# A change to a kernel

A Trainium2 kernel in raw Bass. Each change is traced through the code before it is run; then its result is given, and at the end why.

## The inputs

From the reference program:

~~~python
kernel_name = 'mk_conv_attn_hybrid_d2_conv_nchw128_12ba79'
~~~

The reference program's inputs, by name, type and shape:

~~~text
x: float32 [4, 128, 64, 64]
L0_conv_norm_w: float32 [128]
L0_conv_norm_b: float32 [128]
L0_conv_Wq: float32 [128, 128]
L0_conv_bq: float32 [128]
L0_conv_Wk: float32 [128, 128]
L0_conv_bk: float32 [128]
L0_conv_Wv: float32 [128, 128]
L0_conv_bv: float32 [128]
L0_conv_Wo: float32 [128, 128]
L0_conv_bo: float32 [128]
L1_attn_Wq: float32 [128, 128]
L1_attn_bq: float32 [128]
L1_attn_Wk: float32 [128, 128]
L1_attn_bk: float32 [128]
L1_attn_Wv: float32 [128, 128]
L1_attn_bv: float32 [128]
L1_ffn_router_w: float32 [128, 8]
L1_ffn_router_b: float32 [8]
L1_ffn_expert_w: float32 [8, 128, 128]
L1_ffn_expert_b: float32 [8, 128]
~~~

## The kernel

This version passes the check below. Parts that the changes do not touch are left out, as marked.

~~~python
import concourse.bass as bass
from concourse import mybir
from contextlib import ExitStack
def conv_attn_hybrid_kernel(nc, x, norm_w, norm_b, wq, bq, wk, bk, wv, bv_rows, wo, bo,
                            l1_wqT, l1_bq, l1_wkvT, l1_bkv_rows, router_w, router_b_rows,
                            expert_w, expert_b9, c_ident, c_center, c_mean, c_group, c_sel, c_lower,
                            c_edges, out):
    fp32, bf16, fp16, i32 = mybir.dt.float32, mybir.dt.bfloat16, mybir.dt.float16, mybir.dt.int32
    ALU = mybir.AluOpType
    ACT = mybir.ActivationFunctionType
    AX = mybir.AxisListType
    B, C, N = x.shape
    P = 128
    T = 512
    NCH = N // T
    NALL = B * NCH
    KT = N // P
    KG = 1024
    NG = N // KG
    SLOTS = (T // P) * NG
    HQ = 256
# ... lines 22 to 28 left out
    WR = 8
    E = router_w.shape[1]
    GPARTS = 3
    GROW = 32
# ... lines 33 to 35 left out
    XHAT_MAX = float(4 * N) ** 0.5
    TOP = 32768.0
    PTOP = 16384.0
    RSQRT_SEED = float(0x5F3759DF)
# ... lines 40 to 46 left out
    with ctx:
        def sb(name, shape, dt=fp32):
            return ctx.enter_context(nc.sbuf_tensor(name, shape, dt))
        def pb(name, shape):
            return ctx.enter_context(nc.psum_tensor(name, shape, fp32))
        def sem(name):
            return ctx.enter_context(nc.semaphore(name))
        ident = sb("ident", [P, P])
# ... lines 55 to 60 left out
        edges = sb("edges", [P, 2, 4])
        wq_s, wk_s, wvo_s = (sb(n, [P, P]) for n in ("wq_s", "wk_s", "wvo_s"))
        wq1_s = sb("wq1_s", [P, P])
        wkv1_s = sb("wkv1_s", [P, 2 * P])
        cols = sb("cols", [P, 6])
        gw_c, gb_c, bq_c, bk_c, bo_c, bq1_c = (cols[:, i:i + 1] for i in range(6))
        bkv1_s = sb("bkv1_s", [P, 2 * P])
        rw_s = sb("rw_s", [P, E])
        rb_s = sb("rb_s", [P, E])
        ew_s = sb("ew_s", [P, E, P])
# ... lines 71 to 74 left out
        qh, ql = (sb(n, [P, 2, T], fp16) for n in ("qh", "ql"))
# ... lines 76 to 96 left out
        ipw = sb("ipw", [P, 3])
        sc, nsc, vsc = (sb(n, [P, 1]) for n in ("sc", "nsc", "vsc"))
        tt = sb("tt", [P, 2, T])
        xt = [sb(f"xt{k}", [P, T]) for k in range(2)]
        y = sb("y", [P, T])
# ... lines 102 to 110 stand in the diff
        lg, ex, em, gt = (sb(n, [P, 4, E]) for n in ("lg", "ex", "em", "gt"))
        gt4, gr = (sb(n, [P, 4, GPARTS + 1, E]) for n in ("gt4", "gr"))
        lm, es, er = (sb(n, [P, 4]) for n in ("lm", "es", "er"))
        rank = sb("rank", [P, 4, E])
        gparts = sb("gparts", [P, 4, P], bf16)
        gT = sb("gT", [P, T], bf16)
        zg = sb("zg", [P, 2, T])
        osb = zg[:, 1, :]
        ob = sb("ob", [P, T])
        waste = sb("waste", [P, T], bf16)
        above, equal = (y[:, i * 4 * E * E:(i + 1) * 4 * E * E].rearrange("p (a n) -> p a n", a=4) for i in range(2))
        psS = pb("psS", [P, 2, KG])
        psO = pb("psO", [P, T])
        ps0 = pb("ps0", [P, T])
        ps1 = pb("ps1", [P, T])
        ps2 = pb("ps2", [P, T])
        early_loaded, consts_loaded = sem("early_loaded"), sem("consts_loaded")
        consts_made, consts_cast = sem("consts_made"), sem("consts_cast")
        x_loaded = [sem(f"x_loaded{t}") for t in range(NCH)]
        residual_loaded = sem("residual_loaded")
        wv_turned, wvo_made = sem("wv_turned"), sem("wvo_made")
        setup_step, abs_made, bounds_made, bounds_turned, bounds_shared = (
            sem(n) for n in ("setup_step", "abs_made", "bounds_made", "bounds_turned", "bounds_shared"))
        prep_step, group_summed, h_ready = sem("prep_step"), sem("group_summed"), sem("h_ready")
        k_made, k_high, k_low = sem("k_made"), sem("k_high"), sem("k_low")
        q_made, q_high, q_low = sem("q_made"), sem("q_high"), sem("q_low")
        v_made, v_high, v_low = sem("v_made"), sem("v_high"), sem("v_low")
        scores_ready, max_taken, max_joined, parts_scaled, probs_made = (
            sem(n) for n in ("scores_ready", "max_taken", "max_joined", "parts_scaled", "probs_made"))
        total_made, inverse_made, weights_made = sem("total_made"), sem("inverse_made"), sem("weights_made")
        high_split, low_split = sem("high_split"), sem("low_split")
        turned = [sem(f"turned{i}") for i in range(RH)]
        pv_done, heads_copied, layer0_out = (sem(n) for n in ("pv_done", "heads_copied", "layer0_out"))
        tokens_turned, summed, mean_made, squared, rsqrt_step = (
            [sem(f"{n}{k}") for k in range(2)] for n in
# ... lines 146 to 156 stand in the diff
            sem(n) for n in ("gates_turned", "gates_stored", "gate_spread", "gated", "expert_done",
                             "result_ready", "stored"))
        block = ctx.enter_context(nc.Block())
        early = [(cols[:, i:i + 1], a) for i, a in enumerate((norm_w, norm_b, bq, bk, bo))]
        early = [(ident[:, :], c_ident), (wv_s, wv), (wo_s, wo), (bv_s, bv_rows), (wq_s[:, :], wq), (wk_s[:, :], wk)] + early
        early += [(group[:, :], c_group)]
        late = [(dst[:, :], src) for dst, src in (
            (cols[:, 5:6], l1_bq), (lower, c_lower), (wq1_s, l1_wqT), (wkv1_s, l1_wkvT), (bkv1_s, l1_bkv_rows),
            (rw_s, router_w), (rb_s, router_b_rows))]
        late += [(self32, c_sel), (eb_rest, expert_b9), (edges[:, :, :].rearrange("p a n -> p (a n)"), c_edges),
                 (y[:, 0:P], c_center), (ew_s[:, :, :], expert_w.rearrange("e d c -> d e c"))]
        EARLY, CONSTS = 16 * len(early), 16 * len(late)
        def first_slot(n):
            return LEAD + SLOTS * n
        def side_slot(n):
            return first_slot(n) + SIDE_START - SLOTS
        SCORE_AT = {first_slot(n) + i: (n, i) for n in range(NALL) for i in range(SLOTS)}
        KEY_AT = {first_slot(NCH * b) - KEY_LEAD + g: (b, g) for b in range(B) for g in range(NG)}
        QUERY_AT = {max(0, first_slot(n) - QUERY_LEAD): n for n in range(NALL)}
        QUERY_LOW_AT = {slot + 1: n for slot, n in QUERY_AT.items()}
        VALUE_AT = {first_slot(NCH * b) + VALUE_SLOT + 2 * g: (b, g) for b in range(B) for g in range(NG)}
# ... lines 178 to 189 stand in the diff
        STEPS.update({f"spread{e}": (4, e) for e in range(E)})
# ... lines 191 to 201 stand in the diff
        CLOSER[LAST - 2].update({f"spread{e}": (4, (e + 2) // 2 if e else 0) for e in range(E)})
        CLOSER[LAST - 2].update({f"expert{e}": (4, min((e + 3) // 2, 4)) for e in range(E)})
        CLOSER[LAST - 1].update({f"spread{e}": (3, 5 + e) for e in range(E)})
        CLOSER[LAST - 1].update({f"expert{e}": (3, 6 + e) for e in range(E)})
        CLOSER[LAST].update({f"spread{e}": (2 + (14 + e) // SLOTS, (14 + e) % SLOTS) for e in range(E)})
        CLOSER[LAST].update({f"expert{e}": (2 + (15 + e) // SLOTS, (15 + e) % SLOTS) for e in range(E)})
        DUE = {}
        for m in range(NALL):
# ... lines 210 to 212 left out
        END = side_slot(NALL + 2) + 7
        LOAD_AT = {first_slot(NCH * (b - 1) + t) + (-4 if t else 8): (b, t) for b in range(1, B) for t in range(NCH)}
        STAT_AT = {first_slot(NCH * (b - 1) + t) + (STAT_SLOT if t else 12): (b, t) for b in range(1, B) for t in range(NCH)}
        GROUP_AT = {first_slot(NCH * b - 1) + GROUP_SLOT: b for b in range(1, B)}
        NORM_AT = {first_slot(NCH * b - 1) + NORM_SLOT + t: (b, t) for b in range(1, B) for t in range(NCH)}
        TOTAL_AT = {slot: (SLOTS * n + i) // NG for slot, (n, i) in SCORE_AT.items() if i % NG == NG - 1}
        RING = [("group", 0)]
        for slot in range(END):
# ... lines 221 to 231 left out
        def ring_slot(m, i):
            return ((NB + 2) * (m // NCH) + 2 * (m % NCH) + i) % WR
        def t1_of(m):
            return t1[:, m % 2, :] if m < LAST else h[:, 0:T]
        def gate_bank(m):
            return ps2 if m < LAST - 1 else psS[:, m % 2, 0:T]
        @block.sync
        def _(sp):
            def load_x(b, t):
# ... lines 241 to 243 left out
                tile = slice(t * T, (t + 1) * T)
                sp.dma_start(h[:, tile], x[bass.ds(b, 1), :, tile].rearrange("a c n -> (a c) n")).then_inc(x_loaded[t], 16)
            def load_residual(n):
                if n >= 2:
                    sp.wait_ge(t1_ready, n - 1)
                c = n % NCH
                sp.dma_start(tt[:, n % 2, :], x[bass.ds(n // NCH, 1), :, c * T:(c + 1) * T].rearrange("a c n -> (a c) n")
                             ).then_inc(residual_loaded, 16)
            def store(m):
                sp.wait_ge(result_ready, m + 1)
                c = m % NCH
                sp.dma_start(out[bass.ds(m // NCH, 1), :, c * T:(c + 1) * T].rearrange("a c n -> (a c) n"),
# ... lines 256 to 267 left out
            for dst, src in late:
                sp.dma_start(dst, src).then_inc(consts_loaded, 16)
# ... lines 270 to 281 left out
            sp.wait_ge(stored, 16 * NALL)
        def rsqrt_seed(eng, s, step, base, k):
            eng.tensor_scalar(s[1].bitcast(i32), s[0].bitcast(i32), 1, None, ALU.logical_shift_right).then_inc(step, 1)
            eng.wait_ge(step, base + k + 1)
            eng.tensor_scalar(s[3].bitcast(i32), s[1].bitcast(i32), -1.0, RSQRT_SEED, ALU.mult, ALU.add).then_inc(step, 1)
            eng.tensor_scalar(s[0], s[0], -0.5, None, ALU.mult).then_inc(step, 1)
            return k + 3
        def rsqrt_newton(eng, s, step, base, k, halves):
            for _ in range(3):
# ... lines 291 to 295 left out
                eng.tensor_tensor(s[1], s[2], halves, ALU.add).then_inc(step, 1)
# ... lines 297 to 301 left out
        def _(pool):
# ... lines 303 to 307 left out
            def residual(m):
                pool.wait_ge(heads_copied, m + 1)
                pool.wait_ge(residual_loaded, 16 * (m + 1))
                nc.gpsimd.tensor_tensor(tt[:, m % 2, :], osb, tt[:, m % 2, :], ALU.add).then_inc(layer0_out, 1)
            def join_sums(t):
# ... lines 313 to 317 left out
                nc.gpsimd.tensor_tensor(prod[:, p, 0:2], prod[:, p, 0:2], prod[:, p, 2:4], ALU.add).then_inc(total_made, 1)
                pool.wait_ge(total_made, 3 * t + 2)
                nc.gpsimd.tensor_tensor(total[:, p:p + 1], prod[:, p, 0:1], prod[:, p, 1:2], ALU.add).then_inc(total_made, 1)
# ... lines 321 to 325 left out
            def ln_mean(k, m):
                pool.wait_ge(summed[k], m + 1)
                nc.gpsimd.tensor_scalar(nmean[k][:, :], tsum[k][:, :], -1.0 / C, None, ALU.mult).then_inc(mean_made[k], 1)
            def ln_rsqrt(k, m):
                pool.wait_ge(squared[k], m + 1)
# ... lines 331 to 333 left out
                var, square, half, scale = (rsm[k][:, i, :] for i in range(4))
                nc.gpsimd.tensor_scalar(var, tsq[k][:, :], 1.0 / C, LN_EPS, ALU.mult, ALU.add).then_inc(step, 1)
                pool.wait_ge(step, base + 1)
                nc.gpsimd.tensor_tensor(scale, var, exponent[:, :], ALU.pow).then_inc(step, 1)
                nc.gpsimd.tensor_scalar(half, var, -0.5, None, ALU.mult).then_inc(step, 1)
                pool.wait_ge(step, base + 3)
                nc.gpsimd.tensor_tensor(square, scale, scale, ALU.mult).then_inc(step, 1)
                pool.wait_ge(step, base + 4)
                nc.gpsimd.tensor_tensor(square, square, half, ALU.mult).then_inc(step, 1)
                pool.wait_ge(step, base + 5)
                nc.gpsimd.tensor_tensor(square, square, halves[:, :], ALU.add).then_inc(step, 1)
                pool.wait_ge(step, base + 6)
                nc.gpsimd.tensor_tensor(scale, scale, square, ALU.mult).then_inc(step, 1)
# ... lines 347 to 357 stand in the diff
                pool.wait_ge(compared, m + 1)
                nc.gpsimd.tensor_tensor(equal[:, :, :], equal[:, :, :],
                                        lower[:, :].unsqueeze(1).to_broadcast([P, 4, E * E]), ALU.mult).then_inc(tie_step, 1)
                pool.wait_ge(tie_step, m + 1)
                nc.gpsimd.tensor_tensor(above[:, :, :], above[:, :, :], equal[:, :, :], ALU.add).then_inc(tied, 1)
            def gate_parts(m):
# ... lines 364 to 366 left out
                part = [gparts[:, :, :].rearrange("p a (r n) -> p a r n", n=GROW)[:, :, :, q * E:(q + 1) * E]
                        for q in range(GPARTS)]
                nc.gpsimd.tensor_tensor(gt4[:, :, GPARTS, :], gt4[:, :, 0, :],
                                        rsm[1][:, 3, :].unsqueeze(2).to_broadcast([P, 4, E]), ALU.mult).then_inc(part_step, 1)
                pool.wait_ge(part_step, 4 * m + 1)
                nc.gpsimd.tensor_copy(part[0], gt4[:, :, :, :]).then_inc(part_step, 1)
                pool.wait_ge(part_step, 4 * m + 2)
                nc.gpsimd.tensor_tensor(gr[:, :, :, :], gt4[:, :, :, :], part[0], ALU.subtract).then_inc(part_step, 1)
                pool.wait_ge(part_step, 4 * m + 3)
                nc.gpsimd.tensor_copy(part[1], gr[:, :, :, :]).then_inc(part_step, 1)
                pool.wait_ge(part_step, 4 * m + 4)
                nc.gpsimd.tensor_tensor(part[2], gr[:, :, :, :], part[1], ALU.subtract).then_inc(parted, 1)
            def side(due):
                for m in due.get("residual", []):
                    residual(m)
                for m in due.get("turn0", []):
# ... lines 383 to 389 stand in the diff
                for m in due.get("norm1", []):
                    ln_rsqrt(1, m)
                for m in due.get("compare", []):
                    break_ties(m)
# ... lines 394 to 405 left out
        def _(act):
            for dst, src in early:
                act.dma_start(dst, src).then_inc(early_loaded, 16)
            act.wait_ge(early_loaded, EARLY)
            nc.scalar.activation(cabs, cols[:, 0:4], ACT.Abs).then_inc(abs_made, 1)
            for i, src in enumerate((wq_s, wk_s)):
                nc.scalar.activation(wabs[:, i, :], src[:, :], ACT.Abs).then_inc(abs_made, 1)
# ... lines 413 to 416 left out
            nc.scalar.activation(sel[GROWS:GROWS + E * GPARTS, :, :].rearrange("p a n -> p (a n)"), self32, ACT.Copy).then_inc(consts_cast, 1)
            nc.scalar.activation(identb[:, :], ident[:, :], ACT.Copy).then_inc(consts_cast, 1)
            act.wait_ge(setup_step, WEIGHT_STEPS)
            def normalise(b, t):
                if t == 0:
                    act.wait_ge(prep_step, PREP_STEPS * b + PREP_STEPS)
                tile = h[:, t * T:(t + 1) * T]
                nc.scalar.activation(tile, tile, ACT.Identity, bias=gsm[:, 6:7], scale=gsm[:, 5:6]).then_inc(h_ready, 1)
            def key_high(b, g):
                i = NG * b + g
                act.wait_ge(k_made, i + 1)
                nc.scalar.activation(kh[:, g * KG:(g + 1) * KG], bank("keys", i), ACT.Identity, bias=bk_c).then_inc(k_high, 1)
            def query_high(n):
                act.wait_ge(q_made, n + 1)
                nc.scalar.activation(qh[:, n % 2, :], ps1[:, :], ACT.Identity, bias=bq_c).then_inc(q_high, 1)
            def value_high(b, g):
                i = NG * b + g
                act.wait_ge(v_made, i + 1)
                nc.scalar.activation(vh[:, 8 * g:8 * g + 8, :], bank("values", i).rearrange("p (a n) -> p a n", a=8),
                                     ACT.Copy).then_inc(v_high, 1)
            def part_scales(n, i):
                t = (SLOTS * n + i) // NG
                act.wait_ge(max_joined, t + 1)
                nc.scalar.activation(rescale[:, t % 2, :], nb[:, t % 2, :], ACT.Exp, scale=-1.0,
                                     bias=nbm[:, t % 2:t % 2 + 1]).then_inc(parts_scaled, 1)
            def exponentiate(n, i):
# ... lines 443 to 447 left out
                nc.scalar.activation(probs[:, k % RP, :], bank("scores", k), ACT.Exp, scale=sc[:, :],
                                     bias=nb[:, t % 2, g:g + 1],
                                     accum_out=rowsum[:, t % 2, g:g + 1]).then_inc(probs_made, 1)
            def split_high(n, i):
# ... lines 452 to 457 left out
                nc.scalar.activation(split[:, k % RH, 0, :], probs[:, k % RP, :], ACT.Copy,
                                     scale=weight[:, t % 2, g:g + 1]).then_inc(high_split, 1)
            def copy_heads(n):
# ... lines 461 to 463 left out
                nc.scalar.activation(osb, psO[:, :], ACT.Identity, scale=vsc[:, :], bias=bo_c).then_inc(heads_copied, 1)
            def ln_sums(k, m):
                act.wait_ge(tokens_turned[k], m + 1)
                if m and k == 0:
                    act.wait_ge(scaled, m)
                if m and k == 1:
                    act.wait_ge(squared[1], m)
                for u in range(4):
                    part = slice(u * P, (u + 1) * P)
                    last = nc.scalar.activation(xt[k][:, part], ps0[:, part], ACT.Copy, accum_out=tsum[k][:, u:u + 1])
                last.then_inc(summed[k], 1)
            def ln_squares(k, m, dst):
                act.wait_ge(mean_made[k], m + 1)
                if k == 1 and m:
                    act.wait_ge(squared[1], m)
                    act.wait_ge(rsqrt_step[1], RSQRT_STEPS * (m - 1) + 1)
                for u in range(4):
                    part = slice(u * P, (u + 1) * P)
                    last = nc.scalar.activation(dst[:, part], xt[k][:, part], ACT.Square, bias=nmean[k][:, u:u + 1],
                                                accum_out=tsq[k][:, u:u + 1])
# ... lines 484 to 519 stand in the diff
                    act.wait_ge(gate_spread, E * m)
                nc.scalar.activation(gT[:, :], gate_bank(m)[:, 0:T // 2].bitcast(bf16), ACT.Copy).then_inc(gates_stored, 1)
            def side(due):
                for m in due.get("turn0", []):
                    ln_sums(0, m)
                for m in due.get("squares0", []):
                    ln_squares(0, m, y)
                for m in due.get("scale0", []):
# ... lines 528 to 541 stand in the diff
                    store_gates(m)
            for t in range(NCH):
                normalise(0, t)
            for slot in range(END):
                if slot - DELAY in SCORE_AT:
# ... lines 547 to 560 left out
                if slot in CENTRE_AT:
                    store_centred(CENTRE_AT[slot])
# ... lines 563 to 567 left out
        def _(dve):
            v = nc.vector
            def setup():
# ... lines 571 to 577 left out
                link(v.tensor_copy(wv_t, ps0[:, 0:P]))
# ... lines 579 to 581 left out
                link(v.tensor_copy(wvo_s[:, :], ps0[:, P:2 * P]))
                link(v.tensor_tensor(bo_c, bo_c, ps1[:, 1:2], ALU.add))
                dve.wait_ge(abs_made, 1)
                link(v.scalar_tensor_tensor(most, cabs[:, 0:1], XHAT_MAX, cabs[:, 1:2], ALU.mult, ALU.add))
                tile_statistics(0, 4)
                dve.wait_ge(bounds_made, 1)
                link(v.tensor_tensor(bound[:, 0:2], ps0[:, 0:2], cabs[:, 2:4], ALU.add))
                link(v.tensor_copy(bound[:, 2:3], ps0[:, 2:3]))
                tile_statistics(0, 5)
                dve.wait_ge(bounds_turned, 1)
                link(v.tensor_reduce(amr, ps0[0:3, 0:P], AX.X, ALU.max))
                link(v.tensor_scalar(amd, ident[0:3, 0:3], amr, None, ALU.mult))
                tile_statistics(0, 6)
                dve.wait_ge(bounds_shared, 1)
                link(v.tensor_scalar(ag, ps0[:, 0:3], 1e-15, 1.0 / TOP, ALU.max, ALU.mult))
# ... lines 597 to 599 left out
                link(v.tensor_scalar(sc[:, :], ipw[:, 0:1], ipw[:, 1:2], float(C) ** -0.5, ALU.mult, ALU.mult))
# ... lines 601 to 631 left out
            def tile_statistics(b, t):
                dve.wait_ge(x_loaded[t], 16 * (b + 1))
                v.bn_stats(bstats[:, t, :], h[:, t * T:(t + 1) * T]).then_inc(prep_step, 1)
            def channel_statistics(b):
# ... lines 636 to 639 left out
                v.scalar_tensor_tensor(chst[:, 1:2], chst[:, 0:1], chst[:, 0:1], chst[:, 1:2], ALU.mult,
                                       ALU.add).then_inc(prep_step, 1)
# ... lines 642 to 644 left out
            def group_norm(b):
# ... lines 646 to 649 left out
                link(v.tensor_scalar(s[0], s[4], -1.0, GN_EPS, ALU.mult, ALU.add))
# ... lines 651 to 657 left out
            def key_low(b, g):
# ... lines 659 to 661 left out
                v.scalar_tensor_tensor(kl[:, tile], bank("keys", i), bk_c, kh[:, tile], ALU.add,
                                       ALU.subtract).then_inc(k_low, 1)
            def query_low(n):
                dve.wait_ge(q_high, n + 1)
                v.scalar_tensor_tensor(ql[:, n % 2, :], ps1[:, :], bq_c, qh[:, n % 2, :], ALU.add,
# ... lines 667 to 685 left out
                t, g = k // NG, k % NG
                dve.wait_ge(high_split, k + 1)
                v.scalar_tensor_tensor(split[:, k % RH, 1, :], probs[:, k % RP, :], weight[:, t % 2, g:g + 1],
                                       split[:, k % RH, 0, :], ALU.mult, ALU.subtract).then_inc(low_split, 1)
            def invert_total(t):
# ... lines 691 to 707 stand in the diff
                    for part in (1, 2):
                        last = v.tensor_copy(mst[:, ring_slot(m, i + part), :], ps0[:, part * P:(part + 1) * P])
                    last.then_inc(window_added, 1)
                    return
                first = ring_slot(m, i)
                if first + 1 < WR:
                    have = mst[:, first:first + 2, :].rearrange("p a n -> p (a n)")
                    v.tensor_tensor(have, ps0[:, 0:2 * P], have, ALU.add)
                else:
                    for part in (0, 1):
                        have = mst[:, ring_slot(m, i + part), :]
                        v.tensor_tensor(have, ps0[:, part * P:(part + 1) * P], have, ALU.add)
                v.tensor_copy(mst[:, ring_slot(m, i + 2), :], ps0[:, 2 * P:3 * P]).then_inc(window_added, 1)
            def l1_residual(m):
                dve.wait_ge(attended, m + 1)
                v.tensor_tensor(t1_of(m), ps0[:, :], tt[:, m % 2, :], ALU.add).then_inc(t1_ready, 1)
            def gate_chain(m, k0):
                def link(ins):
                    ins.then_inc(gate_step, 1)
                    link.k += 1
                    dve.wait_ge(gate_step, GATE_STEPS * m + link.k)
                link.k = k0
                return link
            def gate_logits(m):
                dve.wait_ge(logits_made, m + 1)
                link = gate_chain(m, 0)
                dve.wait_ge(rsqrt_step[1], RSQRT_STEPS * (m + 1))
                link(v.tensor_tensor(lg[:, :, :], gate_bank(m)[:, 0:4 * E].rearrange("p (a n) -> p a n", a=4),
                                     rsm[1][:, 3, :].unsqueeze(2).to_broadcast([P, 4, E]), ALU.mult))
                link(v.tensor_tensor(lg[:, :, :], lg[:, :, :],
                                     rb_s[:, :].unsqueeze(1).to_broadcast([P, 4, E]), ALU.add))
                link(v.tensor_reduce(lm[:, :].unsqueeze(2), lg[:, :, :], AX.X, ALU.max))
# ... lines 740 to 746 stand in the diff
                v.tensor_tensor(equal[:, :, :].rearrange("p a (e n) -> p a e n", e=E), other, own,
                                ALU.is_equal).then_inc(compared, 1)
            def gate_weights(m):
                dve.wait_ge(tied, m + 1)
                link = gate_chain(m, 4)
                link(v.tensor_reduce(rank[:, :, :].rearrange("p a n -> p (a n)").unsqueeze(2),
                                     above[:, :, :].rearrange("p a (e n) -> p (a e) n", e=E), AX.X, ALU.add))
                dve.wait_ge(exps_made, m + 1)
                link(v.scalar_tensor_tensor(gt[:, :, :], rank[:, :, :], 1.5, ex[:, :, :], ALU.is_lt, ALU.mult))
                link(v.tensor_reduce(es[:, :].unsqueeze(2), gt[:, :, :], AX.X, ALU.add))
                link(v.reciprocal(er[:, :], es[:, :]))
                thrice = [P, 4, GPARTS, E]
                v.tensor_tensor(gt4[:, :, 0:GPARTS, :], gt[:, :, :].unsqueeze(2).to_broadcast(thrice),
                                er[:, :].unsqueeze(2).unsqueeze(3).to_broadcast(thrice), ALU.mult).then_inc(weighed, 1)
                assert link.k == GATE_STEPS, link.k
            def gate_input(m, e):
                dve.wait_ge(gate_spread, E * m + e + 1)
                if e == 1:
                    dve.wait_ge(layer0_out, min(m + 4, NALL))
                if e >= 2:
                    dve.wait_ge(expert_done, E * m + e - 1)
                v.tensor_tensor(zg[:, e % 2, :], ps2[:, :], t1_of(m), ALU.mult).then_inc(gated, 1)
            def result(m):
                dve.wait_ge(expert_done, E * m + E)
                if m:
                    dve.wait_ge(stored, 16 * m)
                v.tensor_tensor(ob[:, :], ps1[:, :], t1_of(m), ALU.add).then_inc(result_ready, 1)
            def side(due):
                for e in range(E):
                    for m in due.get(f"spread{e}", []):
# ... lines 777 to 786 stand in the diff
                    add_windows(m, 1)
                for m in due.get("logits", []):
                    gate_logits(m)
                for m in due.get("compare", []):
                    gate_compare(m)
                for m in due.get("weights", []):
                    gate_weights(m)
                for m in due.get("attend", []):
# ... lines 795 to 805 left out
            for slot in range(END):
# ... lines 807 to 820 left out
                if slot in GROUP_AT:
                    copy_group_statistics(GROUP_AT[slot])
                if slot - 1 in GROUP_AT:
                    group_norm(GROUP_AT[slot - 1])
                if slot in SIDE_AT:
# ... lines 826 to 831 stand in the diff
            pe.wait_ge(early_loaded, EARLY)
            pe.wait_ge(consts_made, 4)
            mm(ps1[:, 0:1], bv_s, ident[:, 0:1], start=True, stop=True)
            nc.tensor.transpose(ps0[:, 0:P], wv_s, ident[:, :]).then_inc(wv_turned, 1)
            pe.wait_ge(setup_step, 2)
            mm(ps1[:, 1:2], wo_s, bv_c, start=True, stop=True)
            mm(ps0[:, P:2 * P], wv_t, wo_s, start=True, stop=True).then_inc(wvo_made, 1)
            pe.wait_ge(abs_made, 4)
            pe.wait_ge(setup_step, 5)
            for i in range(3):
                last = mm(ps0[:, i:i + 1], wabs[:, i, :], most, start=True, stop=True)
            last.then_inc(bounds_made, 1)
            pe.wait_ge(setup_step, 7)
            mm(ps0[0:3, 0:P], bound, ident[:, :], start=True, stop=True).then_inc(bounds_turned, 1)
            pe.wait_ge(setup_step, 9)
            mm(ps0[:, 0:3], ones[0:3, :], amd, start=True, stop=True).then_inc(bounds_shared, 1)
# ... lines 848 to 861 left out
            def group_statistics(b):
                bank_free("group", b)
                pe.wait_ge(prep_step, PREP_STEPS * b + NCH + 2)
                mm(bank("group", b)[:, 0:2], group[:, :], chst[:, :], start=True, stop=True).then_inc(group_summed, 1)
            def project_keys(b, g):
# ... lines 867 to 869 left out
                for u in range(2):
                    last = mm(bank("keys", i)[:, u * T:(u + 1) * T], wk_s[:, :], h[:, g * KG + u * T:g * KG + (u + 1) * T],
                              start=True, stop=True)
                last.then_inc(k_made, 1)
            def project_queries(n):
# ... lines 875 to 878 left out
                mm(ps1[:, :], wq_s[:, :], h[:, c * T:(c + 1) * T], start=True, stop=True).then_inc(q_made, 1)
            def project_values(b, g):
                i = NG * b + g
                bank_free("values", i)
                for u in range(8):
                    at = g * KG + u * P
                    last = mm(bank("values", i)[:, u * P:(u + 1) * P], h[:, at:at + P], wvo_s[:, :], start=True, stop=True)
                last.then_inc(v_made, 1)
            def scores(n, i):
# ... lines 888 to 894 left out
                dst = bank("scores", k)
                query = slice(i // NG * P, (i // NG + 1) * P)
                for q, key, first, final in ((qh, kh, True, False), (qh, kl, False, False), (ql, kh, False, True)):
                    for half in range(KG // T):
                        at = g * KG + half * T
                        last = mm(dst[:, half * T:(half + 1) * T], q[:, n % 2, query], key[:, at:at + T],
                                  start=first, stop=final)
                last.then_inc(scores_ready, 1)
            def values(n, u, s):
# ... lines 904 to 912 left out
                dst = psO[:, u * HQ:(u + 1) * HQ]
                for w in range(4):
                    kt = 4 * s + w
                    high, low = turned_p[:, u, g, kt % 8, :], turned_p[:, u, g, 8 + kt % 8, :]
                    mm(dst, vh[:, kt, :], high, start=(kt == 0), stop=False)
                    mm(dst, vh[:, kt, :], low, start=False, stop=False)
                    last = mm(dst, vl[:, kt, :], high, start=False, stop=(kt == KT - 1))
                last.then_inc(pv_done, 1)
            def turn_tokens(k, m, src, ready):
                pe.wait_ge(ready, m + 1)
                if k == 0 and m >= 2:
                    pe.wait_ge(summed[1], m - 1)
                for u in range(4):
                    last = nc.tensor.transpose(ps0[:, u * P:(u + 1) * P], src[:, u * P:(u + 1) * P], ident[:, :])
                last.then_inc(tokens_turned[k], 1)
# ... lines 928 to 962 stand in the diff
                pe.wait_ge(t1_ready, m + 1)
                pe.wait_ge(centred_stored, 3)
                if m >= LAST - 1:
                    pe.wait_ge(probs_made, SLOTS * NALL)
                elif m:
                    pe.wait_ge(gated, E * m)
                for u in range(4):
                    last = mm(gate_bank(m)[:, u * E:(u + 1) * E], t1_of(m)[:, u * P:(u + 1) * P], rw_s[:, :], start=True, stop=True)
                last.then_inc(logits_made, 1)
            def centre(i):
                pe.wait_ge(consts_loaded, CONSTS)
                pe.wait_ge(consts_cast, 2)
# ... lines 975 to 982 stand in the diff
                for u in range(4):
                    last = nc.tensor.transpose(dst[:, u * P:(u + 1) * P], gparts[:, u, :], identb[:, :])
                last.then_inc(gates_turned, 1)
            def expert_bias(m):
                pe.wait_ge(gates_stored, m + 1)
                pe.wait_ge(q_low, min(m + 6, NALL))
                if m >= LAST - 2:
                    pe.wait_ge(result_ready, m)
                mm(ps1[:, :], eb_s[:, :], gT[:, :], start=True, stop=False)
            def spread_gate(m, e):
# ... lines 993 to 995 left out
                mm(ps2[:, :], sel[:, e, :], gT[:, :], start=True, stop=True).then_inc(gate_spread, 1)
            def expert(m, e):
                pe.wait_ge(gated, E * m + e + 1)
                mm(ps1[:, :], ew_s[:, e, :], zg[:, e % 2, :], start=False, stop=(e == E - 1)).then_inc(expert_done, 1)
            def side(due):
                for m in due.get("bias", []):
# ... lines 1002 to 1009 left out
                for m in due.get("router", []):
                    router(m)
                for m in due.get("gates", []):
                    turn_gates(m)
                for m in due.get("turn0", []):
# ... lines 1015 to 1030 stand in the diff
                    turn_tokens(1, m, t1_of(m), t1_ready)
            group_statistics(0)
            for slot in range(END):
                if slot in SCORE_AT:
                    scores(*SCORE_AT[slot])
# ... lines 1036 to 1043 left out
                if slot in CENTRE_AT:
                    centre(CENTRE_AT[slot])
# ... lines 1046 to 1049 left out
def kernel(**inputs):
# ... lines 1051 to 1060 left out
    b, c, hh, ww = x.shape
    e = inputs["L1_ffn_router_w"].shape[1]
# ... lines 1063 to 1070 left out
    for i in range(e):
        for part in range(3):
            sel[part * e + i, i * 128:(i + 1) * 128] = 1.0
        lower[i, :i] = 1.0
    edges = np.ones((128, 2, 4), f)
    edges[127, 0, 1::2] = 0.0
    edges[0, 1, 0::2] = 0.0
    w1 = "L1_attn_W"
    arrays = {
# ... lines 1080 to 1085 left out
        "l1_wqT": np.ascontiguousarray(arr(w1 + "q").T), "l1_bq": col("L1_attn_bq"),
        "l1_wkvT": np.ascontiguousarray(np.concatenate([arr(w1 + "k").T, arr(w1 + "v").T], axis=1)),
# ... lines 1088 to 1093 left out
        "c_sel": sel, "c_lower": rows(lower), "c_edges": edges.reshape(128, 8),
    }
    nc = bacc.Bacc("TRN2", target_bir_lowering=False, num_devices=1)
    args = [nc.dram_tensor(n, a.shape, mybir.dt.float32, kind="ExternalInput").ap() for n, a in arrays.items()]
# ... lines 1098 to 1101 left out
~~~

## The check

Each version is built for the chip and then run in the instruction-level simulator with its race detector on. The run must end, and the outputs must be finite and agree with the reference within bounds. A version can fail by a data race, a semaphore race, a deadlock, NaN or inf, wrong values, a read of memory that it has not written, or a refusal by the build. The simulator fills memory that was never written with NaN and refuses most reads of bytes that still belong to an earlier tile.

## Change 1, to the kernel above

~~~diff
--- before.py
+++ after.py
@@ -102,9 +102,10 @@
         tsum, nmean, tsq = ([sb(f"{n}{k}", [P, 4]) for k in range(2)] for n in ("tsum", "nmean", "tsq"))
         noff = sb("noff", [P, 4])
         rsm = [sb(f"rsm{k}", [P, 4, 4]) for k in range(2)]
-        q1 = sb("q1", [P, 2, T])
-        k3 = sb("k3", [P, 4, P])
-        v3 = sb("v3", [P, 4, 3, P])
+        z1 = sb("z1", [P, 2, T])
+        z3 = sb("z3", [P, 4, 3, P])
+        bk1_c = sb("bk1_c", [P, 1])
+        gcur = sb("gcur", [P, 2, P])
         mst = sb("mst", [P, WR, P])
         mcur = sb("mcur", [P, 2, P])
         t1 = sb("t1", [P, 2, T])
@@ -146,11 +147,12 @@
             ("tokens_turned", "summed", "mean_made", "squared", "rsqrt_step"))
         offset_made, scaled, norm_turned, normed = (sem(n) for n in ("offset_made", "scaled", "norm_turned", "normed"))
         centred, centred_stored = sem("centred"), sem("centred_stored")
-        l1_q_made, l1_q_stored, l1_kv_made, l1_kv_stored, edges_masked, block_summed, window_added = (
-            sem(n) for n in ("l1_q_made", "l1_q_stored", "l1_kv_made", "l1_kv_stored", "edges_masked",
-                             "block_summed", "window_added"))
-        window_scaled, attended, t1_ready, logits_made, gate_step, exps_made = (
-            sem(n) for n in ("window_scaled", "attended", "t1_ready", "logits_made", "gate_step", "exps_made"))
+        offset_step, edges_masked, block_summed, window_added = (
+            sem(n) for n in ("offset_step", "edges_masked", "block_summed", "window_added"))
+        valued, valued_stored, mixed, mixed_stored, values_folded = (
+            sem(n) for n in ("valued", "valued_stored", "mixed", "mixed_stored", "values_folded"))
+        attended, t1_ready, logits_made, gate_step, exps_made = (
+            sem(n) for n in ("attended", "t1_ready", "logits_made", "gate_step", "exps_made"))
         compared, tie_step, tied, weighed, part_step, parted = (
             sem(n) for n in ("compared", "tie_step", "tied", "weighed", "part_step", "parted"))
         gates_turned, gates_stored, gate_spread, gated, expert_done, result_ready, stored = (
@@ -178,12 +180,11 @@
         PV_AT = {first_slot(n) + PV_START + UNIT * u + s: (n, u, s)
                  for n in range(NALL) for u in range(2) for s in range(UNIT)}
         SIDE_AT = {side_slot(n) + j: (n, j) for n in range(1, NALL + 4) for j in range(SLOTS)}
-        CENTRE_AT = {first_slot(0) + 8 + 2 * i: i for i in range(3)}
+        CENTRE_AT = {first_slot(0) + 8 + 2 * i: i for i in range(5)}
         HEADS_AT = {first_slot(n) + PV_START + 2 * UNIT - 1: n for n in range(NALL)}
         RESIDUAL_AT = {first_slot(n) + SIDE_START - 2: n for n in range(NALL)}
         STEPS = {"residual": (1, 0), "turn0": (1, 1), "squares0": (1, 2), "norm0": (1, 3), "scale0": (1, 5), "back0": (1, 6),
-                 "pair0": (1, 7), "pair1": (1, 8), "queries": (1, 9), "block0": (1, 10), "block1": (1, 11),
-                 "sums": (2, 12), "attend": (2, 13), "turn1": (2, 15), "sums1": (3, 0), "mean1": (3, 0), "squares1": (3, 3),
+                 "edges": (1, 6), "block0": (1, 8), "block1": (1, 9), "valued": (2, 11), "mixed": (2, 12), "attend": (2, 13), "turn1": (2, 15), "sums1": (3, 0), "mean1": (3, 0), "squares1": (3, 3),
                  "norm1": (3, 5), "router": (3, 9), "logits": (3, 10), "compare": (3, 11), "weights": (3, 12),
                  "parts": (3, 13), "gates": (3, 15), "store_gates": (3, 15), "bias": (4, 0), "result": (4, 9),
                  "store": (4, 10)}
@@ -191,11 +192,11 @@
         STEPS.update({f"expert{e}": (4, e + 1) for e in range(E)})
         LAST = NALL - 1
         CLOSER = {LAST - 2: {"weights": (3, 13), "result": (4, 4), "store": (4, 5)},
-                  LAST - 1: {"sums": (2, 12), "attend": (2, 12), "turn1": (2, 13), "sums1": (2, 13), "mean1": (2, 13),
+                  LAST - 1: {"valued": (2, 10), "mixed": (2, 11), "attend": (2, 12), "turn1": (2, 13), "sums1": (2, 13), "mean1": (2, 13),
                              "squares1": (2, 14), "norm1": (2, 15), "router": (3, 0), "logits": (3, 1), "compare": (3, 1),
                              "weights": (3, 2), "parts": (3, 2), "gates": (3, 3), "store_gates": (3, 4), "bias": (3, 5),
                              "result": (3, 13), "store": (3, 13)},
-                  LAST: {"sums": (1, 13), "attend": (1, 14), "turn1": (2, 0), "sums1": (2, 0), "mean1": (2, 0),
+                  LAST: {"valued": (1, 14), "mixed": (1, 14), "attend": (1, 14), "turn1": (2, 0), "sums1": (2, 0), "mean1": (2, 0),
                          "squares1": (2, 1), "norm1": (2, 3), "router": (2, 2), "logits": (2, 5), "compare": (2, 5),
                          "weights": (2, 7), "parts": (2, 7), "gates": (2, 9), "store_gates": (2, 12), "bias": (2, 14),
                          "result": (3, 6), "store": (3, 6)}}
@@ -347,11 +348,13 @@
                 s = [rsm[k][:, i, :] for i in range(4)]
                 if k == 0:
                     pool.wait_ge(rsqrt_step[0], RSQRT_STEPS * (m + 1))
-                    nc.gpsimd.tensor_tensor(noff[:, :], nmean[0][:, :], s[3], ALU.mult).then_inc(offset_made, 1)
+                    nc.gpsimd.tensor_tensor(noff[:, :], nmean[0][:, :], s[3], ALU.mult).then_inc(offset_step, 1)
+                    pool.wait_ge(offset_step, m + 1)
+                    nc.gpsimd.tensor_scalar(noff[:, :], noff[:, :], 1.0, None, ALU.add).then_inc(offset_made, 1)
             def mask_edges(m):
-                pool.wait_ge(l1_kv_stored, 2 * m + 2)
+                pool.wait_ge(scaled, m + 1)
                 for s in (0, 1):
-                    last = nc.gpsimd.tensor_tensor(v3[:, :, 2 * s, :], v3[:, :, 1, :],
+                    last = nc.gpsimd.tensor_tensor(z3[:, :, 2 * s, :], z3[:, :, 1, :],
                                                    edges[:, s, :].unsqueeze(2).to_broadcast([P, 4, P]), ALU.mult)
                 last.then_inc(edges_masked, 1)
             def break_ties(m):
@@ -383,7 +386,7 @@
                     ln_mean(0, m)
                 for m in due.get("norm0", []):
                     ln_rsqrt(0, m)
-                for m in due.get("queries", []):
+                for m in due.get("edges", []):
                     mask_edges(m)
                 for m in due.get("mean1", []):
                     ln_mean(1, m)
@@ -484,36 +487,40 @@
                 last.then_inc(squared[k], 1)
             def ln_scale(m):
                 act.wait_ge(offset_made, m + 1)
+                if m:
+                    act.wait_ge(block_summed, 2 * m)
                 for u in range(4):
                     part = slice(u * P, (u + 1) * P)
-                    last = nc.scalar.activation(y[:, part], xt[0][:, part], ACT.Identity, scale=rsm[0][:, 3, u:u + 1],
+                    last = nc.scalar.activation(z3[:, u, 1, :], xt[0][:, part], ACT.Identity, scale=rsm[0][:, 3, u:u + 1],
                                                 bias=noff[:, u:u + 1])
                 last.then_inc(scaled, 1)
             def ln_store(m):
                 act.wait_ge(norm_turned, m + 1)
-                nc.scalar.activation(y[:, :], ps0[:, :], ACT.Copy).then_inc(normed, 1)
-            def l1_query(m):
-                act.wait_ge(l1_q_made, m + 1)
-                nc.scalar.activation(q1[:, m % 2, :], ps0[:, :], ACT.Identity, bias=bq1_c).then_inc(l1_q_stored, 1)
-            def scale_window(m):
-                act.wait_ge(window_added, 2 * min(m + 2, NALL))
-                if m == LAST:
-                    act.wait_ge(attended, m)
-                first = ring_slot(m, 1)
-                if first + 1 < WR:
-                    last = nc.scalar.activation(mcur[:, :, :], mst[:, first:first + 2, :], ACT.Copy, scale=float(C) ** -0.5)
-                else:
-                    for part in (0, 1):
-                        last = nc.scalar.activation(mcur[:, part, :], mst[:, ring_slot(m, 1 + part), :], ACT.Copy,
-                                                    scale=float(C) ** -0.5)
-                last.then_inc(window_scaled, 1)
+                nc.scalar.activation(z1[:, m % 2, :], ps0[:, :], ACT.Copy).then_inc(normed, 1)
+            def store_valued(m):
+                act.wait_ge(valued, m + 1)
+                nc.scalar.activation(mcur[:, :, :].rearrange("p a n -> p (a n)"), ps0[:, 0:2 * P], ACT.Copy).then_inc(valued_stored, 1)
+            def store_mixed(m):
+                act.wait_ge(mixed, m + 1)
+                nc.scalar.activation(gcur[:, :, :].rearrange("p a n -> p (a n)"), ps0[:, 2 * P:4 * P], ACT.Copy).then_inc(mixed_stored, 1)
             def exp_logits(m):
                 act.wait_ge(gate_step, GATE_STEPS * m + 4)
                 nc.scalar.activation(ex[:, :, :], em[:, :, :], ACT.Exp).then_inc(exps_made, 1)
             def store_centred(i):
                 act.wait_ge(centred, i + 1)
-                dst = ew_s[:, 4 * i:4 * i + 4, :].rearrange("p a n -> p (a n)") if i < 2 else rw_s[:, :]
-                nc.scalar.activation(dst, ps2[:, 0:dst.shape[1]], ACT.Copy).then_inc(centred_stored, 1)
+                if i < 2:
+                    nc.scalar.activation(ew_s[:, 4 * i:4 * i + 4, :].rearrange("p a n -> p (a n)"), ps2[:, :],
+                                         ACT.Copy).then_inc(centred_stored, 1)
+                if i == 2:
+                    nc.scalar.activation(rw_s[:, :], ps2[:, 0:E], ACT.Copy)
+                    nc.scalar.activation(bk1_c[:, :], ps2[:, 2 * E:2 * E + 1], ACT.Copy).then_inc(centred_stored, 1)
+                if i == 3:
+                    act.wait_ge(centred_stored, 3)
+                    nc.scalar.activation(wq1_s[:, :], ps2[:, 0:P], ACT.Identity, scale=float(C), bias=bq1_c)
+                    nc.scalar.activation(wkv1_s[:, 0:P], ps2[:, P:2 * P], ACT.Identity, scale=float(C),
+                                         bias=bk1_c[:, :]).then_inc(centred_stored, 1)
+                if i == 4:
+                    nc.scalar.activation(wq1_s[:, :], ps2[:, 0:P], ACT.Copy, scale=float(C) ** -2.5).then_inc(centred_stored, 1)
             def store_gates(m):
                 act.wait_ge(gates_turned, m + 1)
                 if m >= LAST - 1:
@@ -528,14 +535,14 @@
                     ln_scale(m)
                 for m in due.get("back0", []):
                     ln_store(m)
-                for m in due.get("queries", []):
-                    l1_query(m)
-                for m in due.get("sums", []):
-                    scale_window(m)
                 for m in due.get("sums1", []):
                     ln_sums(1, m)
                 for m in due.get("squares1", []):
                     ln_squares(1, m, waste)
+                for m in due.get("valued", []):
+                    store_valued(m)
+                for m in due.get("mixed", []):
+                    store_mixed(m)
                 for m in due.get("logits", []):
                     exp_logits(m)
                 for m in due.get("store_gates", []):
@@ -691,17 +698,14 @@
                 dve.wait_ge(total_made, 3 * t + 3)
                 p = t % 2
                 v.reciprocal(inverse[:, p:p + 1], total[:, p:p + 1]).then_inc(inverse_made, 1)
-            def l1_keys_values(m, i):
-                dve.wait_ge(l1_kv_made, 2 * m + i + 1)
-                kv = ps0[:, :].rearrange("p (a n) -> p a n", a=2)
-                v.tensor_tensor(k3[:, 2 * i:2 * i + 2, :], kv[:, :, 0:P],
-                                bkv1_s[:, 0:P].unsqueeze(1).to_broadcast([P, 2, P]), ALU.add)
-                v.tensor_tensor(v3[:, 2 * i:2 * i + 2, 1, :], kv[:, :, P:2 * P],
-                                bkv1_s[:, P:2 * P].unsqueeze(1).to_broadcast([P, 2, P]), ALU.add).then_inc(l1_kv_stored, 1)
+            def fold_values():
+                dve.wait_ge(centred, 4)
+                v.scalar_tensor_tensor(wkv1_s[:, P:2 * P], bkv1_s[:, P:2 * P], 1.0 / C, ps2[:, 2 * P:3 * P], ALU.mult,
+                                       ALU.add).then_inc(values_folded, 1)
             def add_windows(m, i):
                 dve.wait_ge(block_summed, 2 * m + i + 1)
                 if m >= 4:
-                    dve.wait_ge(window_scaled, m - 3)
+                    dve.wait_ge(valued, m - 3)
                 if m or i:
                     dve.wait_ge(window_added, 2 * m + i)
                 if m % NCH == 0 and i == 0:
@@ -740,7 +744,7 @@
                 v.tensor_tensor(em[:, :, :], lg[:, :, :], lm[:, :].unsqueeze(2).to_broadcast([P, 4, E]),
                                 ALU.subtract).then_inc(gate_step, 1)
             def gate_compare(m):
-                dve.wait_ge(l1_q_made, min(m + 3, NALL))
+                dve.wait_ge(squared[0], min(m + 3, NALL))
                 grid = [P, 4, E, E]
                 other, own = lg[:, :, :].unsqueeze(2).to_broadcast(grid), lg[:, :, :].unsqueeze(3).to_broadcast(grid)
                 v.tensor_tensor(above[:, :, :].rearrange("p a (e n) -> p a e n", e=E), other, own, ALU.is_gt)
@@ -777,10 +781,6 @@
                         gate_input(m, e)
                 for m in due.get("result", []):
                     result(m)
-                for m in due.get("pair0", []):
-                    l1_keys_values(m, 0)
-                for m in due.get("pair1", []):
-                    l1_keys_values(m, 1)
                 for m in due.get("block0", []):
                     add_windows(m, 0)
                 for m in due.get("block1", []):
@@ -826,6 +826,8 @@
                     side(DUE.get(SIDE_AT[slot], {}))
                 if slot in QUERY_LOW_AT:
                     query_low(QUERY_LOW_AT[slot])
+                if CENTRE_AT.get(slot) == 3:
+                    fold_values()
         @block.tensor
         def _(pe):
             mm = nc.tensor.matmul
@@ -928,35 +930,35 @@
             def turn_norm(m):
                 pe.wait_ge(scaled, m + 1)
                 for u in range(4):
-                    last = nc.tensor.transpose(ps0[:, u * P:(u + 1) * P], y[:, u * P:(u + 1) * P], ident[:, :])
+                    last = nc.tensor.transpose(ps0[:, u * P:(u + 1) * P], z3[:, u, 1, :], ident[:, :])
                 last.then_inc(norm_turned, 1)
-            def l1_queries(m):
-                pe.wait_ge(l1_kv_stored, 2 * m + 2)
-                mm(ps0[:, :], wq1_s[:, :], y[:, :], start=True, stop=True).then_inc(l1_q_made, 1)
-            def l1_keys_values(m, i):
-                pe.wait_ge(normed, m + 1)
-                if i:
-                    pe.wait_ge(l1_kv_stored, 2 * m + 1)
-                for u in range(2):
-                    last = mm(ps0[:, 2 * u * P:2 * (u + 1) * P], y[:, (2 * i + u) * P:(2 * i + u + 1) * P],
-                              wkv1_s[:, :], start=True, stop=True)
-                last.then_inc(l1_kv_made, 1)
             def l1_block(m, i):
                 pe.wait_ge(edges_masked, m + 1)
-                pe.wait_ge(l1_q_stored, m + 1)
+                pe.wait_ge(normed, m + 1)
                 if i:
                     pe.wait_ge(window_added, 2 * m + 1)
                 for u in range(2):
-                    last = mm(ps0[:, 0:3 * P], k3[:, 2 * i + u, :],
-                              v3[:, 2 * i + u, :, :].rearrange("p a n -> p (a n)"), start=(u == 0), stop=(u == 1))
+                    last = mm(ps0[:, 0:3 * P], z3[:, 2 * i + u, 1, :],
+                              z3[:, 2 * i + u, :, :].rearrange("p a n -> p (a n)"), start=(u == 0), stop=(u == 1))
                 last.then_inc(block_summed, 1)
-            def l1_attend(m):
-                pe.wait_ge(window_scaled, m + 1)
+            def l1_values(m):
+                pe.wait_ge(values_folded, 1)
+                pe.wait_ge(window_added, 2 * min(m + 2, NALL))
                 if m:
                     pe.wait_ge(summed[1], m)
-                pe.wait_ge(l1_q_stored, m + 1)
                 for i in range(2):
-                    last = mm(ps0[:, 2 * i * P:2 * (i + 1) * P], mcur[:, i, :], q1[:, m % 2, 2 * i * P:2 * (i + 1) * P],
+                    last = mm(ps0[:, i * P:(i + 1) * P], mst[:, ring_slot(m, 1 + i), :], wkv1_s[:, P:2 * P],
+                              start=True, stop=True)
+                last.then_inc(valued, 1)
+            def l1_mix(m):
+                pe.wait_ge(centred_stored, 5)
+                pe.wait_ge(valued_stored, m + 1)
+                mm(ps0[:, 2 * P:4 * P], wq1_s[:, :], mcur[:, :, :].rearrange("p a n -> p (a n)"),
+                   start=True, stop=True).then_inc(mixed, 1)
+            def l1_attend(m):
+                pe.wait_ge(mixed_stored, m + 1)
+                for i in range(2):
+                    last = mm(ps0[:, 2 * i * P:2 * (i + 1) * P], gcur[:, i, :], z1[:, m % 2, 2 * i * P:2 * (i + 1) * P],
                               start=True, stop=True)
                 last.then_inc(attended, 1)
             def router(m):
@@ -975,8 +977,19 @@
                 pe.wait_ge(setup_step, SETUP_STEPS)
                 if i:
                     pe.wait_ge(centred_stored, i)
-                src = ew_s[:, 4 * i:4 * i + 4, :].rearrange("p a n -> p (a n)") if i < 2 else rw_s[:, :]
-                mm(ps2[:, 0:src.shape[1]], y[:, 0:P], src, start=True, stop=True).then_inc(centred, 1)
+                if i < 2:
+                    last = mm(ps2[:, :], y[:, 0:P], ew_s[:, 4 * i:4 * i + 4, :].rearrange("p a n -> p (a n)"), start=True, stop=True)
+                if i == 2:
+                    mm(ps2[:, 0:E], y[:, 0:P], rw_s[:, :], start=True, stop=True)
+                    last = mm(ps2[:, 2 * E:2 * E + 1], bkv1_s[:, 0:P], ident[:, 0:1], start=True, stop=True)
+                if i == 3:
+                    mm(ps2[:, 0:P], wq1_s[:, :], y[:, 0:P], start=True, stop=True)
+                    mm(ps2[:, P:2 * P], wkv1_s[:, 0:P], y[:, 0:P], start=True, stop=True)
+                    last = mm(ps2[:, 2 * P:3 * P], y[:, 0:P], wkv1_s[:, P:2 * P], start=True, stop=True)
+                if i == 4:
+                    pe.wait_ge(values_folded, 1)
+                    last = mm(ps2[:, 0:P], wkv1_s[:, 0:P], wq1_s[:, :], start=True, stop=True)
+                last.then_inc(centred, 1)
             def turn_gates(m):
                 pe.wait_ge(parted, m + 1)
                 dst = gate_bank(m)[:, 0:T // 2].bitcast(bf16)
@@ -1015,16 +1028,14 @@
                     turn_tokens(0, m, tt[:, m % 2, :], layer0_out)
                 for m in due.get("back0", []):
                     turn_norm(m)
-                for m in due.get("pair0", []):
-                    l1_keys_values(m, 0)
-                for m in due.get("pair1", []):
-                    l1_keys_values(m, 1)
-                for m in due.get("queries", []):
-                    l1_queries(m)
                 for m in due.get("block0", []):
                     l1_block(m, 0)
                 for m in due.get("block1", []):
                     l1_block(m, 1)
+                for m in due.get("valued", []):
+                    l1_values(m)
+                for m in due.get("mixed", []):
+                    l1_mix(m)
                 for m in due.get("attend", []):
                     l1_attend(m)
                 for m in due.get("turn1", []):
~~~

### Trace

1. Hunks in order.
 - Buffers: `q1`, `k3`, `v3` go; `z1`, `z3`, `bk1_c`, `gcur` come.
 - Semaphores: five l1/window ones go; `offset_step`, `valued`, `valued_stored`, `mixed`, `mixed_stored`, `values_folded` come.
 - Schedule: `CENTRE_AT` has five entries; `edges` (1,6), `block0/1` (1,8)/(1,9), `valued` (2,11), `mixed` (2,12); closers changed.
 - Pool: `noff` gains +1; `mask_edges` works on `z3`.
 - ACT: `ln_scale` writes `z3[:,u,1,:]`, `ln_store` writes `z1`; new `store_valued`, `store_mixed`, longer `store_centred`.
 - DVE: `fold_values` on `ps2`/`wkv1_s`; `add_windows` waits `valued`; `gate_compare` waits `squared[0]`.
 - PE: `l1_block` on `z3`, new `l1_values`, `l1_mix`, `l1_attend` on `gcur`/`z1`, longer `centre`.

2. Space and names. Per partition 4096+2048+6144 bytes leave; 4096+6144+1024 plus a small column arrive. SBUF shrinks. Semaphores change by +1. Printed uses of removed names are all removed; left-out lines cannot be inspected for them.

3. Does the algebra still give layer-1 attention? The offset makes z = xhat + 1, whose channel sum is C. `c_center` is left out; its name and its use on the router suggest I − 1/C. `mm(ps2[:, 0:P], wq1_s, y[:, 0:P])` gives Wq·centre in [out, in]; `scale=float(C), bias=bq1_c` gives Q' with Q'z = C(Wq xhat + bq). Keys match, with `bk1_c` from `bkv1_s[:, 0:P]` against `ident[:, 0:1]`, which picks row 0 of the bias as a column. Values: centre·WvT + b/C, so z·V' = xhat·WvT + b. Entry 4 gives K'ᵀQ' times C^-2.5; the C² cancels and C^-0.5 remains, the scale formerly in `scale_window`.

4. Orientation. `l1_block` sums z zᵀ with a per-token edge factor, so each `mst` window is symmetric and its use as lhsT in `l1_values` loses nothing. The result is G·V' in [key channel, value]. `l1_mix` with lhsT `wq1_s` [key in, query in] yields [query in, value]; `l1_attend` contracts that with `z1`. The formula closes. The +1 adds a component the centred weights cancel, in fp32, at moderate magnitude.

5. Centre chain. PE `centre(i)` waits `centred_stored, i`. For i=2 two ACT reads follow and the last increments. For i=3 ACT waits `centred_stored, 3` before using `bk1_c` as a bias, so the fresh scalar is not read stale. ACT writes `wq1_s` and `wkv1_s[:, 0:P]` after `centred` 4, hence after PE read them. DVE writes `wkv1_s[:, P:2P]`, other columns. `centre(4)` waits `centred_stored` 4 and `values_folded` 1 before it overwrites `ps2`. Constants such as `bq1_c` and `bkv1_s` arrive transitively from PE's `consts_loaded` wait.

6. Is there a bank conflict at i=3? `fold_values` reads `ps2[:, 2P:3P]` after `centred` 4, and ACT reads `ps2[:, 0:2P]` after the same event; nothing orders the two. The Trainium skill's PSUM page says ScalarE and VectorE reads in one bank and quadrant collide on the chip, reads against reads included. The bytes are disjoint and both are reads, so no memory hazard exists in the ordinary sense. Whether the detector counts read against read is not shown by any printed line; this stays an open risk.

7. `y` lifetime. The centre matrix in `y[:, 0:P]` must survive through `centre(3)`. ACT's first `ln_squares(0, 0, y)` follows `store_centred(3)` on ACT if side slot 1 begins after slot +14. `SIDE_START` is left out, but `residual(0)` waits for `heads_copied`, and `HEADS_AT` lies at least 15 slots past `PV_START`, which itself must follow scores. ACT's wait for `centred` 4 then covers the read. Entry 4 does not read `y`.

8. `gate_compare(m)` writes `above`/`equal` in `y`. Its former guard protected the LN output there; now only the squares scratch uses `y`. At n=m+3, j=11 item m+2's squares (j=2) are done: `squared[0] >= m+3` holds them before the write. For LAST-2 the count is NALL, raised at n=LAST+1, j=2, before j=11. Squares of m+3 come a period later, behind Pool's `ln_mean`, which follows `gate_parts(m)`; that function's `weighed` wait is in left-out lines and the guard there is untouched.

9. `z3` reuse. `ln_scale(m)` waits `block_summed, 2*m`. Those matmuls follow `edges_masked` and the transposes of m−1, so PE and Pool readers of `z3` are finished. `mask_edges(m)` waits `scaled, m+1`, so slots 0 and 2 are free too. `l1_block` waits `edges_masked` and `normed`; the latter also shows ACT has read `ps0`. For m=0 no previous reader exists.

10. `noff`: Pool multiplies, waits `offset_step, m+1`, then adds 1.0 and increments `offset_made`. ACT waits only on the second. In-place order across the Q7 cores is closed by the wait. ACT's previous `noff` reads precede `squared[0]`, through which Pool's chain passes.

11. `ps0` for a middle item m=5: at n=7, item 6 runs turn0 j1, back0 j6, blocks j8, j9; then `l1_values(5)` j11 waits `window_added` 14, so DVE has drained item 6. `valued` → `store_valued` → `l1_mix` (waits `valued_stored`) → `store_mixed` → `l1_attend` (waits `mixed_stored`). Each PE write into the bank follows the ACT read. Values in columns 0:2P and mix in 2P:4P are complete one-shot groups, so bit clearing loses nothing. Turn0 of item 7 waits `summed[1]` 6. Turn0 of item 1 has no explicit wait on `add_windows(0,1)`, but the block now runs earlier and PE's route to `layer0_out` passes later DVE splits.

12. Ring. In the first batch, from m = 4 on, item m writes slots 2m..2m+3 mod 8; item m−4 reads the two middle ones. `valued >= m-3` shows that PE has read items up to m−4. `mcur` and `gcur` are rewritten only after a later PE matmul's increment, and matmuls complete in program order by the tensor engine page. `z1[:, m%2]` is rewritten at n=m+1, j6, after attend(m−2) at n=m, j13.

13. Tail deadlock? LAST: `valued`, `mixed`, `attend` all at n=LAST+1, j14. PE issues them in that order; ACT's side runs squares1(LAST−1), then `store_valued`, then `store_mixed`. Squares1 needs Pool's mean from j13, which needs ACT `summed[1]` at j13. `l1_values(LAST)` waits `summed[1] >= LAST`, supplied at j13. LAST−1 uses j10, j11, j12 after LAST's block1 at j9, so `2*min(m+2, NALL)` is reachable. No cycle appears. `values_folded` is raised in DVE slot +14, before PE's slot +16 wait.

14. `ps2` afterwards: `router(0)` waits only `centred_stored, 3`, but PE has already passed `l1_mix`'s wait for 5, so entries 3 and 4 are read out. Operands are legal: Pool touches SBUF only, DVE has one PSUM input, outputs are fp32.

15. Weighing. The algebra, lifetimes and tail close. The riskiest new access is `fold_values` reading `ps2` beside ACT; PE's later write is closed by `pe.wait_ge(values_folded, 1)`, while the read against read remains the one exposure, possible rather than certain. A pass is the more likely outcome, with a bank conflict next.

Verdict before the run: it passes the check (chance of passing: 70 in 100).

### Result

The version failed with a data race.

~~~text
PsumBankConflict: PSUM bank conflict (core 0): Activation READ(ps2) and the earlier DVE READ(ps2) both use PSUM bank 7, partitions 0-31, and nothing orders them: the earlier instruction is DVE instruction #103 and engine Activation is only synchronized with DVE instructions through #101.
Prior Instruction I-9037 : DVE TensorScalarPtr wait:S[centred]>=4 out=[dt.float32@wkv1_s_set+128:[[256, 128], [1, 128]]] in=[dt.float32@bkv1_s_set+128:[[256, 128], [1, 128]], 0.0078125, dt.float32@ps2_set+256:[[512, 128], [1, 128]]] op0=AluOpType.mult reverse0=False op1=AluOpType.add reverse1=False apply_transpose=False is_tensor_scalar_addr=False is_scalar_tensor_tensor=True is_tensor_tensor_scan=False negate_second_output=False  update:S[values_folded]++1
Current Instruction I-4438 : ACT Activation wait:S[centred_stored]>=3 out=[dt.float32@wq1_s_set:[[128, 128], [1, 128]]] in=[dt.float32@ps2_set:[[512, 128], [1, 128]], dt.float32@cols_set+5:[[6, 128], [1, 1]], 128, 0] func=ActivationFunctionType.Identity 
~~~

## Trying a fix

Step 6 found it: at `i == 3` the ACT read of `ps2` columns 0:128 and DVE's `fold_values` read at offset 256 share PSUM bank 7. Both hang on `centred` 4, and nothing orders one after the other. DVE, last in its slot, should wait for `centred_stored` 4.

~~~diff
--- before.py
+++ after.py
@@ -701,4 +701,5 @@
             def fold_values():
                 dve.wait_ge(centred, 4)
+                dve.wait_ge(centred_stored, 4)
                 v.scalar_tensor_tensor(wkv1_s[:, P:2 * P], bkv1_s[:, P:2 * P], 1.0 / C, ps2[:, 2 * P:3 * P], ALU.mult,
                                        ALU.add).then_inc(values_folded, 1)
~~~

The fourth `centred_stored` increment sits on the second ACT read, so `fold_values` follows both. ACT's part of entry 3 waits on nothing from `fold_values`, and `centre(4)` still waits for `values_folded`, so the fifth increment is ordered after the new wait. A cycle would need a left-out ACT wait on later DVE work, which is unlikely. The remaining risk is a fault that the early stop hid, in the `ps0` chain or the bounds. Chance of passing: 83 in 100.

The patched version passed the check.

The run confirms that the added wait orders the two readers and that no further fault stops the check; the patched version was not run on a chip. It cures the fault and gives up the overlap of `fold_values` with both ACT reads. The kept `dve.wait_ge(centred, 4)` is redundant now, since ACT reaches the fourth `centred_stored` only after `centred` 4. No printed line shows another place to mend.

## Why change 1 failed

The rule is that two engines may not use one PSUM bank and 32-partition quadrant at once, reads against reads included, whatever the columns. Before the change only ACT read the centre rounds out of `ps2`, and PE waited for `centred_stored` before the next round, so no second reader existed.

The fault can also strike on a chip: the Trainium skill's PSUM page has a ScalarE read against a VectorE read in one bank and quadrant raising `PSUM_COLLISION`, mostly with wrong data, if the two overlap in time.

The trace in hindsight. Step 6 found the exact pair, said that nothing orders it, and cited the skill's rule on reads. It then left the matter as an "open risk" because no printed line shows whether the detector counts reads, and step 15 called it "possible rather than certain". The rule makes no exception for reads, and an unordered pair is enough for a race detector; it needs no actual overlap. With the pair shown by `dve.wait_ge(centred, 4)` and `act.wait_ge(centred, i + 1)` (ACT's further wait, `act.wait_ge(centred_stored, 3)`, counts only its own increments and does not order it against DVE), a failure was the likelier forecast.

Two smaller counts hold. Step 2's "+1" for semaphores is right: `l1_q_made`, `l1_q_stored`, `l1_kv_made`, `l1_kv_stored` and `window_scaled` go, which is five, and `offset_step`, `valued`, `valued_stored`, `mixed`, `mixed_stored` and `values_folded` come, which is six. Step 13's phrase "DVE slot +14" holds, since `first_slot(0) + 8 + 2 * 3` is +14.

To carry over. When a change lets two engines access one PSUM bank and quadrant, by reads or writes, look for a wait that orders the two accesses. Two readers released by the same matmul's semaphore are not ordered by it, and read against read on disjoint columns still collides.
